# A change to a kernel

A Trainium2 kernel in raw Bass. Each change is traced through the code before it is run; then its result is given, and at the end why.

## The inputs

From the reference program:

~~~python
kernel_name = 'mk_seq_postln_d1_jaxref_r2_d9e247'
~~~

The reference program's inputs, by name, type and shape:

~~~text
L0_attn_x: float32 [4, 2048, 512]
L0_attn_time_maa_x: float32 [1, 1, 512]
L0_attn_time_maa_w: float32 [1, 1, 512]
L0_attn_time_maa_k: float32 [1, 1, 512]
L0_attn_time_maa_v: float32 [1, 1, 512]
L0_attn_time_maa_r: float32 [1, 1, 512]
L0_attn_time_maa_g: float32 [1, 1, 512]
L0_attn_maa_w1: float32 [512, 160]
L0_attn_maa_w2: float32 [5, 32, 512]
L0_attn_time_decay: float32 [1, 1, 512]
L0_attn_td_w1: float32 [512, 64]
L0_attn_td_w2: float32 [64, 512]
L0_attn_u: float32 [16, 32]
L0_attn_Wr: float32 [512, 512]
L0_attn_Wk: float32 [512, 512]
L0_attn_Wv: float32 [512, 512]
L0_attn_Wg: float32 [512, 512]
L0_attn_Wo: float32 [512, 512]
L0_attn_ln_g: float32 [512]
L0_attn_ln_b: float32 [512]
L0_ffn_W_fc: float32 [2048, 512]
L0_ffn_ln_w: float32 [2048]
L0_ffn_ln_b: float32 [2048]
L0_ffn_W_proj: float32 [512, 2048]
~~~

## The kernel

This version passes the check below. Parts that the changes do not touch are left out, as marked.

~~~python
from contextlib import ExitStack
import numpy as np
import concourse.bass as bass
from concourse import mybir
F32 = mybir.dt.float32
F16 = mybir.dt.float16
F32R = mybir.dt.float32r
U32 = mybir.dt.uint32
ALU = mybir.AluOpType
ACT = mybir.ActivationFunctionType
AX = mybir.AxisListType
B, T, C = 4, 2048, 512
HEADS, HD = 16, 32
HID = 2048
MIXR, DECR = 32, 64
CH = 64
COLS = B * CH
KC = C // 128
HPG = 128 // HD
MH = HID // 128
TILES = T // CH
PAIRS = B // 2
BLK = 32
GN_EPS = 1e-5 * 8 ** 2
LN_EPS = 1e-5
GAMMA_EPS = 1e-6
LEVELS = (2, 4, 8, 16)
MAA_X, MAA_W, MAA_K, MAA_V, MAA_R, MAA_G, DECAY, U, LN_G, LN_B = range(10)
NPAR = 10
# ... lines 30 to 36 stand in the diff
W_SEQ = [("l1_0", "dve"), ("l1_1", "dve"), ("l2", "dve"), ("l4", "dve"), ("l8", "dve"), ("l16", "dve"),
         ("l32_0", "act"), ("l32_1", "act"), ("xt0", "dve"), ("xt1", "dve")]
X_SEQ = [("kt0", "act"), ("kt1", "act"), ("kv0", "dve"), ("kv1", "dve")]
F_SEQ = [(f"{n}_{p}", e) for p in range(PAIRS)
         for n, e in (("fc0", "act"), ("fc1", "act"), ("fc2", "act"), ("fc3", "act"), ("pj", "product"), ("st", "stats"))]
F_BANKS = [0, 1, 0, 1, 0, 1, 1, 0, 1, 0, 1, 0]
RB_SEQ = {"l1_0": 0, "l1_1": 1, "l2": 0, "l4": 1, "l8": 0, "l16": 1, "l32": 0}
class Ring:
    def __init__(self, seq, depth, filled, emptied, before={}, banks=None):
# ... lines 46 to 48 left out
        self.before = before
        self.banks = banks or [i % depth for i in range(self.n)]
        assert self.n % depth == 0
    def bank(self, name):
        return self.banks[self.names.index(name)]
    def full(self, it, name):
        return it * self.n + self.names.index(name) + 1 + self.before.get("filled", 0)
    def read(self, it, name):
        i = self.names.index(name)
        return it * self.by.count(self.by[i]) + self.by[:i + 1].count(self.by[i]) + self.before.get(self.by[i], 0)
    def wait_free(self, eng, it, name, first):
# ... lines 60 to 63 left out
        before = self.names[i % self.n]
        eng.wait_ge(self.emptied[self.by[i % self.n]], self.read(it if i >= 0 else it - 1, before))
class FeedForward:
    def __init__(self, alone, normalise=None, tokens=None, up=None, stats=None, down=None, bias=None, finish=None, normed=None, stored=None, fold=None, moments=None, late_normed=None, late_stored=None, settled=None, late=None):
        self.alone, self.tokens, self.up, self.stats, self.down = alone, tokens, up, stats, down
        self.normalise, self.bias, self.finish, self.normed = normalise, bias, finish, normed
        self.late, self.stored, self.fold = late, stored, fold
        self.moments, self.late_normed, self.late_stored, self.settled = moments, late_normed, late_stored, settled
def rwkv_ffn_kernel(nc, x_ch, x_tok, w_all, w1, w2a, w2b, td1, td2, par, wfc, wpj, ffn_wb, c_f32, c_mask, out,
                    tiles=TILES):
    with ExitStack() as ctx:
        def sb(name, shape, dt=F32):
            return ctx.enter_context(nc.sbuf_tensor(name, shape, dt))
        def sem(name):
            return ctx.enter_context(nc.semaphore(name))
        WALL = sb("WALL", [128, 5, KC, C])
        W1 = sb("W1", [128, KC, 5 * MIXR])
# ... lines 81 to 83 left out
        PAR = sb("PAR", [128, KC, NPAR])
        WFC = sb("WFC", [128, KC, HID], F16)
        WPJ = sb("WPJ", [128, MH, C], F16)
        FWB = sb("FWB", [128, 2, MH])
        WSUM = sb("WSUM", [128, C])
        BSUM = sb("BSUM", [128, C])
        CF = sb("CF", [128, c_f32.shape[1]])
        CM = sb("CM", [128, c_mask.shape[1]], U32)
        o = 0
# ... lines 93 to 99 stand in the diff
        MINUS_HALF = CF[:, o:o + 1]; o += 1
        ARENA1 = sb("ARENA1", [128, 8192])
        ARENA2 = sb("ARENA2", [128, 6656])
        RB = [ARENA1[:, 2048 * i:2048 * (i + 1)].rearrange("p (c h t) -> p c h t", c=KC, h=HPG) for i in range(2)]
        AB = ARENA1[:, 4096:6144].rearrange("p (h t) -> p h t", h=HEADS)
# ... lines 105 to 107 left out
        TMA, TMH = K1[:, 0:COLS], K1[:, COLS:2 * COLS]
        TMB, TMBH = K1[0:MIXR, 2 * COLS:3 * COLS], K1[0:MIXR, 3 * COLS:4 * COLS]
        KT = ARENA1[:, 7168:8192].rearrange("p (q n) -> p q n", q=PAIRS)
        S = ARENA2[:, 0:512].rearrange("p (c b n) -> p c b n", b=B, c=KC)
        XF = [ARENA2[:, 512 + 1024 * i:1536 + 1024 * i] for i in range(2)]
        YSB, YSQ = XF
        KM = ARENA2[:, 2560:3584]
        RM = ARENA2[:, 3584:4608]
        XTOK = KM.rearrange("p (h c) -> p h c", h=PAIRS)
        D = ARENA2[:, 4608:5632]
        G = ARENA2[:, 5632:6656]
        XT = sb("XT", [128, KC * B, CH + 1])
        XX = sb("XX", [128, KC * B, CH])
        MTALL = sb("MT", [128, 5, COLS], F32R)
        MT = [MTALL[:, f, :] for f in range(5)]
        TZ = sb("TZ", [128, 128])[:, :]
        TOT = {1: D}
        for n in (2, 4, 8, 16, 32, 64):
            TOT[n] = sb(f"TOT{n}", [128, KC * COLS // n])[:, :]
        V = sb("V", [128, PAIRS, C])
        RS = sb("RS", [128, PAIRS, KC, HPG])
# ... lines 129 to 138 left out
        GR = sb("GR", [128, 2, 128])
# ... lines 140 to 155 left out
        psP = ctx.enter_context(nc.psum_tensor("psP", [128, 2, 512], F32))
        psW = ctx.enter_context(nc.psum_tensor("psW", [128, 2, 512], F32))
        psX = ctx.enter_context(nc.psum_tensor("psX", [128, 512], F32))
        psY = ctx.enter_context(nc.psum_tensor("psY", [128, 512], F32))
        psF = ctx.enter_context(nc.psum_tensor("psF", [128, 2, 512], F32))
        const_in, weights_in, values_in = sem("const_in"), sem("weights_in"), sem("values_in")
        raw_in = [sem(f"raw_in{k}") for k in range(8)]
        below_ready = sem("below_ready")
        xt_in, xtok_in, out_stored = sem("xt_in"), sem("xtok_in"), sem("out_stored")
        quantised = sem("quantised")
        su_dve, su_pe, su_pool = sem("setup_dve"), sem("setup_pe"), sem("setup_pool")
        p_full, p_act, p_dve = sem("p_full"), sem("p_read_act"), sem("p_read_dve")
        m_full, m_dve = sem("m_full"), sem("m_read_dve")
        w_full, w_act, w_dve = sem("w_full"), sem("w_read_act"), sem("w_read_dve")
        x_full, x_act, x_dve = sem("x_full"), sem("x_read_act"), sem("x_read_dve")
        tm_first, tm_ready, down_step = sem("tm_first"), sem("tm_ready"), sem("down_step")
        f_full, f_act = sem("f_full"), sem("f_read_act")
        f_stats, f_product = sem("f_read_stats"), sem("f_read_product")
        y_full, y_copied, y_squared = sem("y_full"), sem("y_copied"), sem("y_squared")
        xx_ready, xm_ready, xf_ready = sem("xx_ready"), sem("xm_ready"), sem("xf_ready")
        tm_rounded, mt_high, mt_low, w2_split = sem("tm_rounded"), sem("mt_high"), sem("mt_low"), sem("w2_split")
        gate_tanh, d_ready = sem("gate_tanh"), sem("d_ready")
        k1_even, k1_odd = sem("k1_even"), sem("k1_odd")
        rb_act, rb_dve = sem("rb_act"), sem("rb_dve")
        r_scaled, k_scaled, tot_ready = sem("r_scaled"), sem("k_scaled"), sem("tot_ready")
# ... lines 181 to 186 stand in the diff
        hhi_ready, hlo_ready, sums_added, sums_folded = sem("hhi_ready"), sem("hlo_ready"), sem("sums_added"), sem("sums_folded")
        root_taken = sem("root_taken")
        setup_step, st_step, o_step, out_ready = sem("setup_step"), sem("st_step"), sem("o_step"), sem("out_ready")
        P = Ring(P_SEQ, 2, p_full, {"act": p_act, "dve": p_dve})
        M = Ring(M_SEQ, 2, m_full, {"dve": m_dve, "tanh": tm_ready}, {"filled": 2, "dve": 2, "tanh": 2})
        M_BANKS = (psX, psY)
        W = Ring(W_SEQ, 2, w_full, {"act": w_act, "dve": w_dve})
        X = Ring(X_SEQ, 1, x_full, {"act": x_act, "dve": x_dve})
        F = Ring(F_SEQ, 2, f_full, {"act": f_act, "stats": f_stats, "product": f_product}, banks=F_BANKS)
        xprev, xcur = XT[:, :, 0:CH], XT[:, :, 1:CH + 1]
        def cc(buf, c):
            return buf[:, c * COLS:(c + 1) * COLS]
        def halves(buf, n):
            v = buf.rearrange("p (q two n) -> p q two n", two=2, n=n)
# ... lines 201 to 203 left out
        def rows(h):
            return slice(HD * h, HD * (h + 1))
        def level_queries(i, n, h):
            return (RB[i % 2][rows(h), :, h, :].rearrange("p c (q n) -> p c q n", n=n),
                    halves(RM[rows(h), :], n)[1].rearrange("p (c q) n -> p c q n", c=KC))
        NPL = len(LEVELS) + 2
# ... lines 210 to 263 left out
        def _(pe):
            pe.wait_ge(su_dve, 1)
            pe.wait_ge(const_in, 16 * 4)
            pe.matmul(psP[:, 0, 0:1], ONES, SC[:, 8:9], start=True, stop=True).then_inc(su_pe, 1)
            pe.wait_ge(su_dve, 2)
            pe.matmul(psP[:, 1, 0:1], ONES, SC[:, 9:10], start=True, stop=True).then_inc(su_pe, 1)
            pe.wait_ge(su_dve, 3)
            pe.transpose(psX[0:2, 0:128], SC[:, 10:12], IDENT).then_inc(su_pe, 1)
            pe.wait_ge(su_dve, 4)
            pe.matmul(psY[:, 0:1], ONES[0:2, :], SC[0:2, 14:15], start=True, stop=True)
            pe.matmul(psY[:, 1:2], ONES[0:2, :], SC[0:2, 15:16], start=True, stop=True).then_inc(su_pe, 1)
            def against_second(v):
                for m in range(MH):
                    for part, h in enumerate((VHI, VLO)):
                        mm = pe.matmul(psW[:, v, :], h[:, v, m:m + 1].broadcast_to([128, 128]), WPJ[:, m, :],
                                       start=(m == 0 and part == 0), stop=(m == MH - 1 and part == 1))
                mm.then_inc(su_pe, 1)
            pe.wait_ge(su_dve, 5)
            pe.wait_ge(quantised, 8)
# ... lines 283 to 295 stand in the diff
                pe.wait_ge(mt_low, 10 * (t + 1) + 2 * f + 2)
                lhs, rhs = W2S[:, f, :], MT[f]
                for g in range(2):
                    wait_free(f"{name}{g}")
                    for c in range(2):
                        mm = pe.matmul(M_BANKS[M.bank(f"{name}{g}")][:, COLS * c:COLS * (c + 1)],
# ... lines 302 to 307 stand in the diff
                    M.wait_free(pe, it, name, first)
                def channels(name, w, f, slot, groups=(0, 1)):
                    pe.wait_ge(xf_ready, 5 * it + f + 1)
                    for g in groups:
                        P.wait_free(pe, it, f"{name}{g}", first)
                        for c in range(2):
                            for k in range(KC):
                                mm = pe.matmul(psP[:, P.bank(f"{name}{g}"), COLS * c:COLS * (c + 1)],
                                               WALL[:, w, k, 128 * (2 * g + c):128 * (2 * g + c + 1)], cc(XF[slot], k),
                                               start=(k == 0), stop=(k == KC - 1))
                        mm.then_inc(p_full, 1)
# ... lines 319 to 321 left out
                for k in range(KC):
                    for h in range(2):
                        mm = pe.matmul(psP[DECR * h:DECR * (h + 1), P.bank("td1"), 0:128], TD1[:, k, :], cc(XF[1], k)[:, 128 * h:128 * (h + 1)],
                                       start=(k == 0), stop=(k == KC - 1), skip_group_check=True)
                mm.then_inc(p_full, 1)
# ... lines 327 to 329 left out
                pe.wait_ge(p_act, P.read(it, "td1"))
                for h in range(2):
                    P.wait_free(pe, it, f"td2{h}", first)
                for c in range(KC):
                    for h in range(2):
                        r = slice(DECR * h, DECR * (h + 1))
                        mm = pe.matmul(psP[:, P.bank(f"td2{h}"), 128 * c:128 * (c + 1)], TD2[r, 128 * c:128 * (c + 1)], TZ[r, :],
                                       start=True, stop=True)
                        if c == KC - 1:
                            mm.then_inc(p_full, 1)
# ... lines 340 to 346 left out
                for p in range(PAIRS):
                    P.wait_free(pe, it, f"v{p}", first)
                    for k in range(KC):
                        mm = pe.matmul(psP[:, P.bank(f"v{p}"), :], cc(XF[1], k)[:, 128 * p:128 * (p + 1)],
# ... lines 351 to 361 left out
                for p in range(PAIRS):
# ... lines 363 to 366 left out
                    for c in range(KC):
                        for q in range(4):
                            o = 128 * p + BLK * q
                            mm = pe.matmul(psW[BLK * q:BLK * (q + 1), W.bank(name), 128 * c:128 * (c + 1)],
# ... lines 371 to 376 left out
                for i, n in enumerate(LEVELS):
# ... lines 378 to 382 left out
                    for c in range(KC):
                        for q in range(8):
                            o = 256 * (q // 4) + 64 * c
                            mm = pe.matmul(psW[BLK * (q % 4):BLK * (q % 4 + 1), W.bank(name), o:o + 64],
# ... lines 387 to 395 left out
                for p in range(PAIRS):
                    name = f"l32_{p}"
                    W.wait_free(pe, it, name, first)
                    for c in range(KC):
                        for h in range(2):
                            b = 2 * p + h
                            mm = pe.matmul(psW[64 * h:64 * h + BLK, W.bank(name), 128 * c:128 * (c + 1)],
# ... lines 403 to 407 left out
                def keys(p):
                    X.wait_free(pe, it, f"kt{p}", first)
                    for c in range(KC):
                        mm = pe.transpose(psX[:, 128 * c:128 * (c + 1)], cc(KM, c)[:, 128 * p:128 * (p + 1)], IDENT)
                    mm.then_inc(x_full, 1)
                def from_state(p):
# ... lines 414 to 418 left out
                    for c in range(KC):
                        for h in range(2):
                            b = 2 * p + h
                            for g in range(HPG):
                                pe.matmul(psY[rows(g), 128 * c + CH * h:128 * c + CH * (h + 1)], S[rows(g), c, b, :],
                                          cc(RM, c)[rows(g), CH * b:CH * (b + 1)], start=(c == 0 and h == 0), stop=False,
                                          skip_group_check=True)
                def from_chunk(p):
# ... lines 427 to 430 left out
                    for c in range(KC):
                        for h in range(HPG):
                            mm = pe.matmul(psY[rows(h), 128 * c:128 * (c + 1)], V[:, p, 128 * c + HD * h:128 * c + HD * (h + 1)],
                                           AB[:, HPG * c + h, :], start=False, stop=True, skip_group_check=True)
                    mm.then_inc(y_full, 1)
                pe.wait_ge(m_dve, M.read(it, "mg1"))
                pe.wait_ge(k_scaled, NPL * it + 6)
                keys(0)
                pe.wait_ge(su_pool, 2)
                pe.wait_ge(r_scaled, NPL * it + 6)
                pe.wait_ge(p_act, P.read(it, "v1"))
# ... lines 442 to 444 left out
                if ffn:
                    ffn.up(1, 0)
                from_state(1)
                from_chunk(1)
                if ffn:
                    ffn.up(1, 1)
                def values(p):
                    for c in range(KC):
                        for h in range(2):
                            r = slice(CH * h, CH * (h + 1))
                            o = BLK * (PAIRS * c + p)
                            for g in range(HPG):
                                n = slice(128 * c + HD * g, 128 * c + HD * (g + 1))
                                mm = pe.matmul((psX, psY)[h][rows(g), o:o + HD], KT[r, p, n], V[r, p, n],
                                               start=True, stop=True, skip_group_check=True)
                            if p == PAIRS - 1 and c == KC - 1:
                                mm.then_inc(x_full, 1)
                pe.wait_ge(su_pool, 2)
                pe.wait_ge(x_act, X.read(it, "kt1"))
                pe.wait_ge(y_copied, 2 * it + 2)
                values(0)
                values(1)
                if ffn:
# ... lines 468 to 485 stand in the diff
                        for p in range(PAIRS):
                            mm = pe.transpose(psP[:, P.bank(f"rb{g}"), COLS * c + 128 * p:COLS * c + 128 * (p + 1)],
                                              RSX[:, p, 128 * (2 * g + c):128 * (2 * g + c + 1)], IDENT)
# ... lines 489 to 497 stand in the diff
                    for k in range(KC):
                        mm = pe.matmul(psP[:, P.bank(f"wo{p}"), :], cc(YSB, k)[:, 128 * p:128 * (p + 1)], WALL[:, W_O, k, :],
                                       start=(k == 0), stop=(k == KC - 1))
                    mm.then_inc(p_full, 1)
                    if p == 0:
# ... lines 503 to 505 left out
            def feed_forward(j, before):
                first = before is None
                def tokens():
                    for p in range(PAIRS):
                        pe.wait_ge(x1_ready, 2 * j + p + 1)
                        W.wait_free(pe, j, f"xt{p}", first)
                        for c in range(KC):
                            mm = pe.transpose(psW[:, W.bank(f"xt{p}"), 128 * c:128 * (c + 1)], X1[:, p, 128 * c:128 * (c + 1)], IDENT)
                        mm.then_inc(w_full, 1)
                def up(p, g):
                    if g == 0:
                        pe.wait_ge(w_dve, W.read(j, f"xt{p}"))
                    name = f"fc{g}_{p}"
                    F.wait_free(pe, j, name, first)
                    for m in range(4):
                        for k in range(KC):
                            for part, x in enumerate((XHI, XLO)):
                                mm = pe.matmul(psF[:, F.bank(name), 128 * m:128 * (m + 1)],
                                               WFC[:, k, 128 * (4 * g + m):128 * (4 * g + m + 1)], x[:, p, k, :],
                                               start=(k == 0 and part == 0), stop=(k == KC - 1 and part == 1))
                    mm.then_inc(f_full, 1)
                def stats(p):
                    pe.wait_ge(sums_folded, 2 * (PAIRS * j + p) + 2)
                    F.wait_free(pe, j, f"st_{p}", first)
                    for i in range(2):
                        mm = pe.matmul(psF[:, F.bank(f"st_{p}"), i:i + 1], GR[:, i, :], ONES[:, 0:1], start=True, stop=True)
                    mm.then_inc(f_full, 1)
                def down(j, p, part):
# ... lines 534 to 536 left out
                    for m in range(MH // 4 * part, MH // 4 * (part + 1)):
                        for h in (HHI, HLO):
                            mm = pe.matmul(psF[:, F.bank(f"pj_{p}"), :], h[:, m, :], WPJ[:, m, :],
                                           start=(m == 0 and h is HHI), stop=(m == MH - 1 and h is HLO))
                    mm.then_inc(f_full if part == 3 else down_step, 1)
                def alone():
                    late()
                    tokens()
                    for p in range(PAIRS):
                        for g in range(4):
                            up(p, g)
# ... lines 548 to 550 left out
                def late():
                    if not first:
                        down(before, 1, 3)
                return FeedForward(tokens=tokens, up=up, stats=stats, down=lambda p, part: down(j, p, part), late=late, alone=alone)
            over_tiles(pe, tile, feed_forward)
        @block.scalar
# ... lines 557 to 581 stand in the diff
                for g in range(2):
                    act.wait_ge(p_full, P.full(it, f"td2{g}"))
                    for k in range(KC):
                        e = act.activation(cc(D, k)[:, 128 * g:128 * (g + 1)], psP[:, P.bank(f"td2{g}"), 128 * k:128 * (k + 1)], ACT.Exp,
                                           bias=PAR[:, k, DECAY:DECAY + 1])
                    e.then_inc(p_act, 1)
                act.wait_ge(p_act, P.read(it, "td21"))
                act.activation(D, D, ACT.Exp, scale=-1.0).then_inc(d_ready, 1)
                if ffn:
                    ffn.tokens()
                if not first:
                    act.wait_ge(x_full, X.full(it - 1, "kv1"))
                    act.wait_ge(p_dve, P.read(it - 1, "wo1"))
                act.wait_ge(mt_low, 10 * (it + 1))
                for g in range(2):
                    act.wait_ge(p_full, P.full(it, f"k{g}"))
                    src = psP[:, P.bank(f"k{g}"), :]
                    copy(halves(K1[:, 512 * g:512 * (g + 1)], 1)[0], halves(src, 1)[0]).then_inc(k1_even, 1)
                    copy(KM[:, 512 * g:512 * (g + 1)], src).then_inc(p_act, 1)
                for p in range(PAIRS):
                    act.wait_ge(p_full, P.full(it, f"v{p}"))
                    if ffn and p == 0:
                        ffn.up(0, 0)
                    copy(V[:, p, :], psP[:, P.bank(f"v{p}"), :]).then_inc(p_act, 1)
                for g in range(2):
                    act.wait_ge(p_full, P.full(it, f"r{g}"))
                    if ffn and g == 0:
                        ffn.up(0, 1)
                    copy(RM[:, 512 * g:512 * (g + 1)], psP[:, P.bank(f"r{g}"), :]).then_inc(p_act, 1)
                act.wait_ge(p_act, P.read(it, "r1"))
                for p in range(PAIRS):
                    if not first:
                        act.wait_ge(w_full, W.full(it - 1, "l32_1" if p == 0 else "l16"))
# ... lines 615 to 626 left out
                for i, n in enumerate(LEVELS + (BLK,)):
                    act.wait_ge(r_scaled, NPL * it + i + 1)
                    act.wait_ge(w_full, W.full(it, W_SEQ[i][0]))
                    for h in range(HPG - 1):
                        dst, src = level_queries(i, n, h)
# ... lines 632 to 637 left out
                def matrices(p):
                    if not first or p:
                        act.wait_ge(y_full, 2 * it + p)
                    if p == 0:
                        act.wait_ge(w_dve, W.read(it, "l16"))
                    for q in range(3 if p else 4):
                        r = slice(BLK * q, BLK * (q + 1))
                        e = copy(AB[r, :, BLK * q:BLK * (q + 1)],
                                 A[r, 512 * p:512 * (p + 1)].rearrange("p (h t) -> p h t", h=HEADS))
                    e.then_inc(ab_diag, 1)
                    act.wait_ge(w_full, W.full(it, f"l32_{p}"))
                    for h in range(2):
                        r = slice(64 * h, 64 * h + BLK)
                        e = copy(AB[r, :, 64 * h + BLK:64 * h + 2 * BLK],
                                 psW[r, W.bank(f"l32_{p}"), :].rearrange("p (h t) -> p h t", h=HEADS))
                    e.then_inc(w_act, 1)
                def squares(p):
                    act.wait_ge(y_copied, 2 * it + p + 1)
                    act.activation(YSQ.rearrange("p (c t) -> p c t", c=KC)[:, :, 128 * p:128 * (p + 1)],
                                   YSB.rearrange("p (c t) -> p c t", c=KC)[:, :, 128 * p:128 * (p + 1)], ACT.Square).then_inc(y_squared, 1)
                matrices(0)
                for q in range(PAIRS):
                    act.wait_ge(x_full, X.full(it, f"kt{q}"))
                    copy(KT[:, q, :], psX[:, :]).then_inc(x_act, 1)
                matrices(1)
                squares(0)
                if ffn:
                    ffn.up(1, 0)
                squares(1)
                if ffn:
# ... lines 668 to 681 stand in the diff
                    for p in range(PAIRS):
                        act.wait_ge(w_full, W.full(j, f"xt{p}"))
                        copy(XHI[:, p, :, :], psW[:, W.bank(f"xt{p}"), :].rearrange("p (c t) -> p c t", c=KC)).then_inc(xhi_ready, 1)
                def up(p, g):
                    u = 4 * p + g
                    act.wait_ge(f_full, F.full(j, f"fc{g}_{p}"))
                    if u >= 2 or not first:
                        act.wait_ge(hlo_ready, 8 * j + u - 1)
                        act.wait_ge(sums_added, 3 * (PAIRS * j + p) + (-1, 0, 1, 1)[g])
                    act.activation(GG[:, u % 2, 0, :], psF[:, F.bank(f"fc{g}_{p}"), :], ACT.Gelu).then_inc(f_act, 1)
                    act.wait_ge(f_act, 8 * j + u + 1)
                    if p or not first:
                        if g == 3:
                            act.wait_ge(f_full, F.full(j if p else j - 1, f"pj_{1 - p}"))
                        else:
                            act.wait_ge(down_step, 6 * j + 3 * p - 2 + g)
                    for m in range(4):
                        k = 4 * g + m
                        e = act.activation(HHI[:, k, :], GG[:, u % 2, 0, 128 * m:128 * (m + 1)], ACT.Copy, scale=FWB[:, 0, k:k + 1])
                    e.then_inc(hhi_ready, 1)
                    act.activation(GG[:, u % 2, 1, :], GG[:, u % 2, 0, :], ACT.Square).then_inc(g_squared, 1)
# ... lines 703 to 710 left out
        def _(pool):
# ... lines 712 to 726 left out
            for i in range(3):
                if i:
                    pool.wait_ge(w2_split, 2 * i)
                w = W2S[:, 2 * i:min(2 * i + 2, 5), :]
                pool.tensor_copy(w, W2RAW[i]).then_inc(w2_split, 1)
# ... lines 732 to 741 stand in the diff
                pool.wait_ge(mt_low, 10 * (t + 1) + 10)
            pool.wait_ge(w2_split, 6)
            mix_low(-1)
            def inverse_root(v):
                return pool.tensor_tensor(v, v, MINUS_HALF.broadcast_to([128, v.shape[1]]), ALU.pow)
            def tile(it, first, ffn):
                pool.wait_ge(xt_in, 16 * (it + 1))
                for f, name in ((1, "mk1"), (2, "mv1"), (3, "mr1"), (4, "mg1")):
                    pool.wait_ge(m_dve, M.read(it, name))
                    v = XF[(f + 1) % 2].rearrange("p (q t) -> p q t", t=CH)
# ... lines 752 to 754 left out
                    if f == 3:
                        pool.wait_ge(p_act, P.read(it, "k1"))
                        pool.tensor_tensor(halves(K1, 1)[1].rearrange("p (c q) n -> p c (q n)", c=KC),
                                           halves(KM, 1)[1].rearrange("p (c q) n -> p c (q n)", c=KC),
                                           PAR[:, :, U:U + 1].broadcast_to([128, KC, COLS // 2]), ALU.mult).then_inc(k1_odd, 1)
# ... lines 760 to 768 left out
                pool.wait_ge(w_dve, W.read(it, "l16"))
                r = slice(BLK * 3, BLK * 4)
                pool.tensor_tensor(AB[r, :, BLK * 3:BLK * 4], A[r, 512:1024].rearrange("p (h t) -> p h t", h=HEADS),
                                   ONES[r, 0:BLK].unsqueeze(1).broadcast_to([BLK, HEADS, BLK]), ALU.mult).then_inc(ab_rest, 1)
                pool.wait_ge(ab_rest, it + 1)
                pool.wait_ge(tot_ready, NPL * it + 6)
                pool.wait_ge(y_full, 2 * it + 2)
                if not first:
                    pool.wait_ge(x_dve, X.read(it - 1, "kv1"))
# ... lines 778 to 788 left out
            def feed_forward(j, before):
                first = before is None
                def bias():
# ... lines 792 to 821 left out
        def _(dve):
# ... lines 823 to 906 left out
            def decay_input(t):
                mix(t, 0, "mw", None)
                dve.wait_ge(m_dve, M.read(t, "mw1"))
# ... lines 910 to 915 left out
            dve.tensor_scalar(BSUM[:, :], psW[:, 1, :], AMAX[:, 1:2], None, ALU.mult).then_inc(su_dve, 1)
            decay_input(-1)
            def tile(it, first, ffn):
                dve.wait_ge(tm_ready, M.read(it - 1, "w1b"))
# ... lines 920 to 928 left out
                if ffn:
                    ffn.late_normed()
                    ffn.up(0, 0)
                    ffn.late_stored()
                mix(it, 4, "mg", "v1")
                if ffn:
                    ffn.up(0, 1)
                def queries(i, n):
                    dve.wait_ge(r_scaled, NPL * it + i + 1)
# ... lines 938 to 966 stand in the diff
                        dve.wait_ge(w_full, W.full(it - 1, "l32_1" if p == 0 else "l16"))
                    for h in range(HPG):
                        e = dve.tensor_tensor(RB[p][rows(h), :, h, 0:128:2],
# ... lines 970 to 977 stand in the diff
                    dve.wait_ge(ab_diag, 2 * it)
                    dve.wait_ge(ab_rest, it)
                for p in range(PAIRS):
                    dve.wait_ge(w_full, W.full(it, f"l1_{p}"))
                    dve.tensor_tensor(A[:, 512 * p:512 * (p + 1)].rearrange("p (h t) -> p h t", t=BLK),
                                      psW[:, W.bank(f"l1_{p}"), :].rearrange("p (h t) -> p h t", t=BLK),
                                      MASK1.unsqueeze(1).broadcast_to([128, HEADS, BLK]), ALU.mult).then_inc(w_dve, 1)
                dve.wait_ge(w_dve, W.read(it, "l1_1"))
# ... lines 986 to 997 stand in the diff
                    mask = CM[:, 16 * i:16 * (i + 1)].rearrange("p (q n) -> p q n", n=n).unsqueeze(1).broadcast_to([128, 2 * HEADS, nq, n])
# ... lines 999 to 1007 stand in the diff
                if ffn:
                    ffn.finish()
                for g in range(2):
                    dve.wait_ge(gate_tanh, 2 * it + g + 1)
                    dve.scalar_tensor_tensor(out=G[:, 512 * g:512 * (g + 1)], in0=G[:, 512 * g:512 * (g + 1)], scalar=1.0,
                                             in1=psP[:, P.bank(f"g{g}"), :], op0=ALU.add, op1=ALU.mult).then_inc(p_dve, 1)
                def outputs(p):
                    dve.wait_ge(y_full, 2 * it + p + 1)
                    dve.tensor_copy(YSB.rearrange("p (c t) -> p c t", c=KC)[:, :, 128 * p:128 * (p + 1)],
                                    psY[:, :].rearrange("p (c t) -> p c t", c=KC)).then_inc(y_copied, 1)
                def state(h):
                    dve.wait_ge(x_full, X.full(it, f"kv{h}"))
                    dve.wait_ge(s_decayed, it + 1)
                    s = S.rearrange("p c (q two) n -> p (c q) two n", two=2)[:, :, h, :]
                    dve.tensor_tensor(s, s, (psX, psY)[h][:, 0:KC * PAIRS * HD].rearrange("p (k n) -> p k n", n=HD), ALU.add).then_inc(x_dve, 1)
                outputs(0)
                dve.wait_ge(m_dve, M.read(it, "mg1"))
# ... lines 1025 to 1028 left out
                if ffn:
                    ffn.up(1, 0)
                state(0)
                state(1)
                if ffn:
                    ffn.up(1, 1)
                if ffn:
# ... lines 1036 to 1044 stand in the diff
                                grow(RS[:, :, :, :].rearrange("p q c h -> p (q c h)"), HD)).then_inc(rs_inv, 1)
                dve.wait_ge(y_copied, 2 * it + 2)
                for g in range(2):
                    dve.wait_ge(p_full, P.full(it, f"rb{g}"))
                    v = YSB[:, 512 * g:512 * (g + 1)]
                    dve.tensor_tensor(v, v, psP[:, P.bank(f"rb{g}"), :], ALU.mult).then_inc(p_dve, 1)
                    dve.wait_ge(p_dve, P.read(it, f"rb{g}"))
                    for k in (2 * g, 2 * g + 1):
                        dve.tensor_scalar(cc(YSB, k), cc(YSB, k), PAR[:, k, LN_G:LN_G + 1], PAR[:, k, LN_B:LN_B + 1],
                                          ALU.mult, ALU.add).then_inc(y_affine, 1)
                dve.wait_ge(y_affine, KC * it + 4)
                dve.wait_ge(p_dve, P.read(it, "g1"))
                dve.tensor_tensor(YSB[:, 512:1024], YSB[:, 512:1024], G[:, 512:1024], ALU.mult).then_inc(z_ready, 1)
                if ffn:
                    ffn.up(1, 3)
# ... lines 1060 to 1065 left out
                for p in range(PAIRS):
                    dve.wait_ge(p_full, P.full(it, f"wo{p}"))
                    dve.tensor_tensor(X1[:, p, :], psP[:, P.bank(f"wo{p}"), :], XTOK[:, p, :], ALU.add).then_inc(p_dve, 1)
                    dve.wait_ge(p_dve, P.read(it, f"wo{p}"))
# ... lines 1070 to 1078 left out
            def feed_forward(j, before):
# ... lines 1080 to 1101 left out
                def up(p, g):
                    u = 4 * p + g
                    dve.wait_ge(hhi_ready, 8 * j + u + 1)
                    for m in range(4):
                        k = 4 * g + m
                        e = dve.scalar_tensor_tensor(out=HLO[:, k, :], in0=GG[:, u % 2, 0, 128 * m:128 * (m + 1)], scalar=FWB[:, 0, k:k + 1],
                                                     in1=HHI[:, k, :], op0=ALU.mult, op1=ALU.subtract)
                    e.then_inc(hlo_ready, 1)
                    if g:
                        add(p, g)
# ... lines 1112 to 1138 left out
                def normed(j, p):
                    dve.wait_ge(f_product, F.read(j, f"pj_{p}"))
# ... lines 1141 to 1146 left out
                def stored(j, p):
                    dve.wait_ge(root_taken, 2 * (PAIRS * j + p) + 2)
                    dve.tensor_scalar(OUT[:, p, :], OUT[:, p, :], FMV[:, p, 0:1], OSD[:, p:p + 1],
                                      ALU.subtract, ALU.mult).then_inc(out_ready, 1)
# ... lines 1151 to 1156 left out
                def alone():
# ... lines 1158 to 1163 left out
                    for p in range(PAIRS):
                        for g in range(4):
                            up(p, g)
# ... lines 1167 to 1170 left out
                return FeedForward(normalise=normalise, tokens=tokens, up=up, stats=stats, finish=lambda: finish(j, 0), normed=lambda: normed(j, 0),
                                   stored=lambda: stored(j, 0), fold=fold, moments=lambda: late(moments), late=lambda: late(product), late_normed=lambda: late(normed), late_stored=lambda: late(stored), alone=alone)
            over_tiles(dve, tile, feed_forward)
def _constants():
    p = np.arange(128)
# ... lines 1176 to 1182 stand in the diff
    f = np.concatenate([ident, blk, ones, head_mean, mask1, eps], 1).astype(np.float32)
    masks = []
    for n in LEVELS:
        r = np.arange(16)[None, :]
        masks.append((s // (2 * n) == r // n) & (s % (2 * n) < n))
    return f, np.concatenate(masks, 1).astype(np.uint32)
def kernel(**inputs):
    import concourse.bacc as _bacc
    from concourse.bass_utils import run_bass_kernel_spmd as _run
    g = {k.replace("L0_attn_", "a_").replace("L0_ffn_", "f_"): np.asarray(v) for k, v in inputs.items()}
# ... lines 1193 to 1195 left out
    padded = np.pad(x, ((0, 0), (1, 0), (0, 0)))
    cuts = np.stack([padded[:, i * CH:i * CH + CH + 1] for i in range(TILES)])
    cuts = np.concatenate([cuts, np.zeros_like(cuts[:1])])
    x_ch = cuts.reshape(TILES + 1, B, CH + 1, KC, 128).transpose(0, 4, 3, 1, 2).reshape(TILES + 1, 128, KC * B, CH + 1)
    x_tok = x.reshape(PAIRS, 2, TILES, CH, C).transpose(2, 1, 3, 0, 4).reshape(TILES, 128, PAIRS, C)
    w_all = np.stack([by_part(g[n].T) for n in ("a_Wr", "a_Wk", "a_Wv", "a_Wg", "a_Wo")], 1)
    par = np.stack([g[n].reshape(KC, 128).T for n in
# ... lines 1203 to 1221 left out
~~~

## The check

Each version is built for the chip and then run in the instruction-level simulator with its race detector on. The run must end, and the outputs must be finite and agree with the reference within bounds. A version can fail by a data race, a semaphore race, a deadlock, NaN or inf, wrong values, a read of memory that it has not written, or a refusal by the build. The simulator fills memory that was never written with NaN and refuses most reads of bytes that still belong to an earlier tile.

## Change 1, to the kernel above

~~~diff
--- before.py
+++ after.py
@@ -30,7 +30,7 @@
 MIX_PAR = (MAA_W, MAA_K, MAA_V, MAA_R, MAA_G)
 W_R, W_K, W_V, W_G, W_O = range(5)
 P_SEQ = [("td1", "act"), ("td20", "act"), ("td21", "act"), ("k0", "act"), ("k1", "act"), ("v0", "act"), ("v1", "act"),
-         ("r0", "act"), ("r1", "act"), ("g0", "dve"), ("g1", "dve"), ("var", "act"), ("rb0", "dve"), ("rb1", "dve"),
+         ("r0", "act"), ("r1", "act"), ("g0", "dve"), ("g1", "dve"), ("var", "dve"), ("rb0", "dve"), ("rb1", "dve"),
          ("wo0", "dve"), ("wo1", "dve")]
 M_SEQ = ([(f"{m}{g}", "dve") for m in ("mk", "mv", "mr", "mg") for g in range(2)]
          + [("w1a", "tanh"), ("w1b", "tanh"), ("mw0", "dve"), ("mw1", "dve")])
@@ -93,7 +93,7 @@
         IDENT = CF[:, o:o + 128]; o += 128
         BLKMASK = CF[:, o:o + 128]; o += 128
         ONES = CF[:, o:o + 128]; o += 128
-        HEAD_MEAN = CF[:, o:o + HPG]; o += HPG
+        HEAD_MEAN = CF[:, o:o + HD]; o += HD
         MASK1 = CF[:, o:o + BLK]; o += BLK
         EPS = CF[:, o:o + 2]; o += 2
         ZERO = CF[:, o:o + 1]; o += 1
@@ -181,6 +181,7 @@
         ab_diag, ab_rest = sem("ab_diag"), sem("ab_rest")
         s_decayed = sem("s_decayed")
         rs_inv, y_affine, z_ready = sem("rs_inv"), sem("y_affine"), sem("z_ready")
+        deviations, turned = sem("deviations"), sem("turned")
         bn_done, mv_ready, rstd_ready = sem("bn_done"), sem("mv_ready"), sem("rstd_ready")
         x1_ready, xhi_ready, x1_biased = sem("x1_ready"), sem("xhi_ready"), sem("x1_biased")
         g_squared = sem("g_squared")
@@ -283,13 +284,20 @@
             against_second(0)
             pe.wait_ge(weights_in, 16 * NWEIGHTS)
             pe.wait_ge(su_pool, 1)
-            def tanh_argument(ps, lo, n):
+            def tanh_argument(name):
+                ps = M_BANKS[M.bank(name)]
                 for k in range(KC):
-                    mm = pe.matmul(ps, W1[:, k, lo:lo + n], cc(XF[1], k), start=(k == 0), stop=(k == KC - 1))
+                    if name == "w1a":
+                        mm = pe.matmul(ps[:, 0:COLS], W1[:, k, 0:4 * MIXR], cc(XF[1], k), start=(k == 0), stop=(k == KC - 1))
+                    else:
+                        for q in range(4):
+                            mm = pe.matmul(ps[MIXR * q:MIXR * (q + 1), 0:CH], W1[:, k, 4 * MIXR:5 * MIXR],
+                                           cc(XF[1], k)[:, CH * q:CH * (q + 1)], start=(k == 0), stop=(k == KC - 1),
+                                           skip_group_check=True)
                 return mm
             pe.wait_ge(xm_ready, 1)
-            tanh_argument(psX[:, 0:COLS], 0, 4 * MIXR).then_inc(tm_first, 1)
-            tanh_argument(psY[0:MIXR, 0:COLS], 4 * MIXR, MIXR).then_inc(tm_first, 1)
+            tanh_argument("w1a").then_inc(tm_first, 1)
+            tanh_argument("w1b").then_inc(tm_first, 1)
             against_second(1)
             def mix(t, f, name, wait_free):
                 pe.wait_ge(mt_high, 5 * (t + 1) + f + 1)
@@ -302,6 +310,7 @@
                                        lhs[:, 128 * (2 * g + c):128 * (2 * g + c + 1)], rhs, start=True, stop=True)
                     mm.then_inc(m_full, 1)
             pe.wait_ge(w2_split, 6)
+            pe.wait_ge(tm_ready, 2)
             mix(-1, 0, "mw", lambda name: None)
             def tile(it, first, ffn):
                 def wait_free(name):
@@ -468,18 +477,21 @@
                     ffn.up(1, 2)
                 pe.wait_ge(y_squared, 2 * it + 2)
                 P.wait_free(pe, it, "var", first)
+                for c in range(KC):
+                    mm = pe.matmul(psP[HD * c:HD * (c + 1), P.bank("var"), 0:COLS], HEAD_MEAN, cc(YSQ, c),
+                                   start=True, stop=True, skip_group_check=True)
+                mm.then_inc(p_full, 1)
+                if ffn:
+                    ffn.up(1, 3)
+                pe.wait_ge(deviations, it + 1)
                 for p in range(PAIRS):
-                    for c in range(KC):
-                        o = HEADS * p + HPG * c
-                        mm = pe.matmul(psP[:, P.bank("var"), o:o + HPG], cc(YSQ, c)[:, 128 * p:128 * (p + 1)], HEAD_MEAN,
-                                       start=True, stop=True, skip_group_check=True)
-                mm.then_inc(p_full, 1)
-                if ffn:
-                    ffn.up(1, 3)
+                    mm = pe.transpose(psP[:, P.bank("var"), COLS + 128 * p:COLS + 128 * (p + 1)], D[:, 128 * p:128 * (p + 1)], IDENT)
+                mm.then_inc(turned, 1)
+                if ffn:
                     ffn.down(1, 0)
                     ffn.down(1, 1)
                     ffn.down(1, 2)
-                pe.wait_ge(rs_inv, 2 * it + 2)
+                pe.wait_ge(rs_inv, it + 1)
                 for g in range(2):
                     P.wait_free(pe, it, f"rb{g}", first)
                     for c in range(2):
@@ -489,9 +501,9 @@
                     mm.then_inc(p_full, 1)
                 pe.wait_ge(xm_ready, it + 2)
                 pe.wait_ge(x_dve, X.read(it, "kv1"))
-                for name, lo, n in (("w1a", 0, 4 * MIXR), ("w1b", 4 * MIXR, MIXR)):
+                for name in ("w1a", "w1b"):
                     wait_free(name)
-                    tanh_argument(M_BANKS[M.bank(name)][0:n, 0:COLS], lo, n).then_inc(m_full, 1)
+                    tanh_argument(name).then_inc(m_full, 1)
                 pe.wait_ge(z_ready, 2 * it + 2)
                 for p in range(PAIRS):
                     P.wait_free(pe, it, f"wo{p}", first)
@@ -557,25 +569,34 @@
         def _(act):
             def copy(o, i):
                 return act.activation(o, i, ACT.Copy)
-            def mix_high(t):
+            def high(t, f):
+                src = TMA[rows(f), :] if f < 4 else TMB
+                copy(MT[f][rows(0), :], src)
+                copy(MT[f][rows(2), :], src).then_inc(mt_high, 1)
+            def mix_high(t, arguments, n):
+                act.wait_ge(tm_ready, M.read(t, "w1a"))
+                copy(TMH.bitcast(F32R), TMA[:, :]).then_inc(tm_rounded, 1)
+                high(t, 0)
+                act.wait_ge(arguments, n)
+                ps = M_BANKS[M.bank("w1b")]
+                for q in range(4):
+                    e = act.activation(TMB[:, CH * q:CH * (q + 1)], ps[MIXR * q:MIXR * (q + 1), 0:CH], ACT.Tanh)
+                e.then_inc(tm_ready, 1)
+                for f in range(1, 4):
+                    high(t, f)
                 act.wait_ge(tm_ready, M.read(t, "w1b"))
-                copy(TMH.bitcast(F32R), TMA[:, :]).then_inc(tm_rounded, 1)
                 copy(TMBH.bitcast(F32R), TMB[:, :]).then_inc(tm_rounded, 1)
-                for f in range(5):
-                    src = TMA[rows(f), :] if f < 4 else TMB
-                    copy(MT[f][rows(0), :], src)
-                    copy(MT[f][rows(2), :], src).then_inc(mt_high, 1)
+                high(t, 4)
             act.wait_ge(su_dve, 6)
             act.wait_ge(su_pool, 2)
             act.wait_ge(tm_first, 1)
             act.activation(TMA[:, :], psX[:, 0:COLS], ACT.Tanh).then_inc(tm_ready, 1)
-            act.wait_ge(tm_first, 2)
-            act.activation(TMB[:, :], psY[0:MIXR, 0:COLS], ACT.Tanh).then_inc(tm_ready, 1)
-            mix_high(-1)
+            mix_high(-1, tm_first, 2)
             def tile(it, first, ffn):
                 act.wait_ge(p_full, P.full(it, "td1"))
                 act.activation(TZ[:, :], psP[:, P.bank("td1"), 0:128], ACT.Tanh).then_inc(p_act, 1)
                 if not first:
+                    act.wait_ge(turned, it)
                     act.wait_ge(tot_ready, NPL * it)
                     act.wait_ge(r_scaled, NPL * it)
                     act.wait_ge(k_scaled, NPL * it)
@@ -668,14 +689,11 @@
                     for g in range(1, 4):
                         ffn.up(1, g)
                 act.wait_ge(p_full, P.full(it, "var"))
-                act.activation(RS[:, :, :, :], psP[:, P.bank("var"), 0:PAIRS * HEADS].rearrange("p (q c h) -> p q c h", q=PAIRS, c=KC),
-                               ACT.Sqrt, bias=EPS[:, 0:1]).then_inc(p_act, 1)
+                act.activation(D[:, 0:COLS], psP[:, P.bank("var"), 0:COLS], ACT.Sqrt, bias=EPS[:, 0:1]).then_inc(deviations, 1)
                 act.wait_ge(m_full, M.full(it, "w1a"))
                 act.wait_ge(mt_low, 10 * (it + 1))
                 act.activation(TMA[:, :], M_BANKS[M.bank("w1a")][:, 0:COLS], ACT.Tanh).then_inc(tm_ready, 1)
-                act.wait_ge(m_full, M.full(it, "w1b"))
-                act.activation(TMB[:, :], M_BANKS[M.bank("w1b")][0:MIXR, 0:COLS], ACT.Tanh).then_inc(tm_ready, 1)
-                mix_high(it)
+                mix_high(it, m_full, M.full(it, "w1b"))
             def feed_forward(j, before):
                 first = before is None
                 def tokens():
@@ -732,10 +750,12 @@
                 pool.wait_ge(w2_split, 2 * i + 1)
                 pool.tensor_tensor(w[64:128, :, :], W2RAW[i][64:128, :, :], w[64:128, :, :].bitcast(F32), ALU.subtract).then_inc(w2_split, 1)
             def mix_low(t):
-                pool.wait_ge(tm_rounded, 2 * t + 4)
+                pool.wait_ge(tm_rounded, 2 * t + 3)
                 for n in range(10):
                     if n:
                         pool.wait_ge(mt_low, 10 * (t + 1) + n)
+                    if n == 8:
+                        pool.wait_ge(tm_rounded, 2 * t + 4)
                     f = n // 2
                     whole, high = (TMA[rows(f), :], TMH[rows(f), :]) if f < 4 else (TMB, TMBH)
                     pool.tensor_tensor(MT[f][rows(1 + 2 * (n % 2)), :], whole, high, ALU.subtract).then_inc(mt_low, 1)
@@ -938,29 +958,31 @@
                     dve.wait_ge(w_full, W.full(it, W_SEQ[i][0]))
                     dst, src = level_queries(i, n, HPG - 1)
                     dve.tensor_copy(dst, src).then_inc(rb_dve, 1)
-                def scale(i, n):
-                    scale_right(i, n)
-                    scale_left(i, n)
+                def totals():
+                    for i in range(NPL):
+                        t = TOT[2 ** i].rearrange("p (q two) -> p two q", two=2)
+                        if i:
+                            dve.wait_ge(tot_ready, NPL * it + i)
+                        dve.tensor_tensor(TOT[2 ** (i + 1)], t[:, 0, :], t[:, 1, :], ALU.mult).then_inc(tot_ready, 1)
                 def scale_right(i, n):
                     tl = TOT[n].rearrange("p (q two) -> p two q", two=2)[:, 0, :]
                     right = halves(RM, n)[1]
                     dve.wait_ge(rb_act, 7 * it + i + 2)
                     dve.wait_ge(rb_dve, 7 * it + i + 2)
+                    if i:
+                        dve.wait_ge(r_scaled, NPL * it + i)
                     dve.tensor_tensor(right, right, grow(tl, n), ALU.mult).then_inc(r_scaled, 1)
-                    if 0 < i < NPL - 1:
-                        queries(i, 2 * n)
                 def scale_left(i, n):
-                    tl, tr = TOT[n].rearrange("p (q two) -> p two q", two=2)[:, 0, :], TOT[n].rearrange("p (q two) -> p two q", two=2)[:, 1, :]
+                    tr = TOT[n].rearrange("p (q two) -> p two q", two=2)[:, 1, :]
                     if i == 0:
                         dve.wait_ge(k1_odd, it + 1)
                     else:
                         dve.wait_ge(w_full, W.full(it, f"l{n}" if n < 32 else "l32_1"))
+                        dve.wait_ge(k_scaled, NPL * it + i)
                     left = halves(KM, n)[0]
                     dve.tensor_tensor(left, left, grow(tr, n), ALU.mult).then_inc(k_scaled, 1)
-                    dve.tensor_tensor(TOT[2 * n], tl, tr, ALU.mult).then_inc(tot_ready, 1)
-                    dve.wait_ge(tot_ready, NPL * it + i + 1)
-                    dve.wait_ge(r_scaled, NPL * it + i + 1)
-                    dve.wait_ge(k_scaled, NPL * it + i + 1)
+                dve.wait_ge(d_ready, it + 1)
+                totals()
                 dve.wait_ge(p_act, P.read(it, "r1"))
                 for p in range(PAIRS):
                     if not first:
@@ -970,8 +992,9 @@
                                                RM[rows(h), :].rearrange("p (c t) -> p c t", c=KC)[:, :, 128 * p:128 * (p + 1):2],
                                                PAR[rows(h), :, U:U + 1].broadcast_to([HD, KC, 64]), ALU.mult)
                     e.then_inc(rb_dve, 1)
-                dve.wait_ge(d_ready, it + 1)
-                scale(0, 1)
+                dve.wait_ge(tot_ready, NPL * it + 6)
+                scale_right(0, 1)
+                scale_left(0, 1)
                 queries(0, 2)
                 if not first:
                     dve.wait_ge(p_dve, P.read(it - 1, "rb1"))
@@ -986,12 +1009,14 @@
                 if ffn:
                     ffn.up(0, 2)
                 scale_right(1, 2)
+                queries(1, 4)
                 if ffn:
                     ffn.up(0, 3)
                 for i, n in enumerate(LEVELS):
-                    if i:
-                        scale_right(i + 1, n)
+                    scale_right(i + 2, 2 * n)
                     scale_left(i + 1, n)
+                    if i + 2 < NPL - 1:
+                        queries(i + 2, 4 * n)
                     av = A.rearrange("p (h q two n) -> p h q two n", two=2, n=n, h=2 * HEADS)[:, :, :, 1, :]
                     nq = 16 // n
                     data = psW[:, W.bank(f"l{n}"), :].rearrange("p (h q n) -> p h q n", h=2 * HEADS, n=n)
@@ -999,9 +1024,8 @@
                     after_wait(i)
                     dve.copy_predicated(av, mask, data).then_inc(w_dve, 1)
                     dve.wait_ge(w_dve, W.read(it, f"l{n}"))
-                    if ffn and n == 2:
+                    if ffn and n == 4:
                         ffn.fold(0, 0)
-                scale_right(5, 32)
                 if ffn:
                     ffn.fold(0, 1)
                 scale_left(5, 32)
@@ -1036,9 +1060,9 @@
                     ffn.up(1, 2)
                 dve.wait_ge(p_full, P.full(it, "var"))
                 mixed_by_x(it + 1)
-                dve.wait_ge(p_act, P.read(it, "var"))
-                dve.reciprocal(RS[:, :, :, :], RS[:, :, :, :]).then_inc(rs_inv, 1)
-                dve.wait_ge(rs_inv, 2 * it + 1)
+                dve.wait_ge(turned, it + 1)
+                dve.reciprocal(RS[:, :, :, :], psP[:, P.bank("var"), COLS:2 * COLS].rearrange("p (q c h) -> p q c h", q=PAIRS, c=KC)[:, :, :, 0:HPG]).then_inc(p_dve, 1)
+                dve.wait_ge(p_dve, P.read(it, "var"))
                 dve.wait_ge(ab_diag, 2 * it + 2)
                 dve.wait_ge(ab_rest, it + 1)
                 dve.tensor_copy(RSX.rearrange("p q (h j) -> p (q h) j", j=HD),
@@ -1176,7 +1200,7 @@
     ident = np.eye(128)
     blk = (p[:, None] // HD == p[None, :] // HD) * 1.0
     ones = np.ones((128, 128))
-    head_mean = (p[:, None] // HD == np.arange(HPG)[None, :]) / HD
+    head_mean = (p[:, None] // HD == np.arange(HD)[None, :]) / HD
     s, t = p[:, None] % BLK, np.arange(BLK)[None, :]
     mask1 = ((s == t) | ((s % 2 == 0) & (t == s + 1))) * 1.0
     eps = np.tile(np.array([[GN_EPS, LN_EPS, 0.0, -0.5]]), (128, 1))
~~~

### Trace

1. Hunks in order.
- P_SEQ: `var` moves from reader act to dve.
- HEAD_MEAN widens from 4 to 32 columns of CF; `_constants` widens too.
- New semaphores `deviations` and `turned`.
- PE `tanh_argument`: w1b is split over four 32-partition strips of psY. `tm_ready >= 2` is added before `mix(-1,...)`.
- PE `var`: four matmuls into psP columns 0:256, then two transposes of D into 256:512. The `rs_inv` count drops to one per tile.
- ACT: `mix_high` is reordered around w1b; a `turned` wait is added; Sqrt now goes to D.
- Pool `mix_low`: waits in two steps.
- DVE: `totals()` is taken out first, the scale order changes, `fold(0,0)` moves to n == 4, and reciprocal reads psP.

2. Ring counts. `P.by` now has 9 act entries and 7 dve entries. ACT's var activation no longer increments p_act. DVE's reciprocal increments p_dve between g1 and rb0, matching the sequence, so `P.read(it,"var")` = 7it+3. The rb0, rb1, wo0 and wo1 reads are 4..7. The printed waits all go through `P.read`. Literal counts in omitted lines cannot be checked.

3. Variance layout. var has index 11, so bank 1. Its previous occupant is g0 (index 9), guarded by `P.wait_free`. Output strip c is partitions 32c..32c+31 by 256 tokens. lhsT is [128,32], with column j equal to 1/32 where p//32 == j, and zero for j of 4 or more. All 128 partitions are written, and the unused rows give sqrt(eps), which is finite. Transpose p gives row = token, column = 32c+j. The rearrange of 256 columns with q=2, c=4 leaves h=32, and `[:, :, :, 0:HPG]` selects j<4. That is RS[token,q,c,h] exactly as before, shape [128,2,4,4] on both sides. VectorE may read PSUM fp32, and there is one tensor input.

4. Can PE and ACT or DVE meet in psP bank 1? PE's transposes wait `deviations >= it+1`, which is ACT's completed read. DVE reads after `turned >= it+1`. rb1, next in bank 1, waits for var's p_dve, and `rs_inv >= it+1` comes later still. The four strips start in different quadrants, each with its own `start=True`, and nothing accumulates across them. The bank is never shared in time.

5. D as a buffer for deviations. Its DVE readers are `totals` at i=0, `scale_right(0)` and `scale_left(0)`. ACT's Sqrt follows p_full var, which follows y_squared, hence y_full, before which PE waited `r_scaled` and `k_scaled` 6it+6. k_scaled 6 follows totals in DVE's waited chain (`tot_ready, NPL * it + 6`). Next tile: Exp into D waits `turned >= it`. After tile 0, turned is 1 and tile 1 waits for 1. Closed on both sides. Aliases of D in omitted declarations are not visible.

6. RS and RSX. DVE now both writes and reads RS. The copy follows `dve.wait_ge(p_dve, P.read(it, "var"))`, so the read-after-write is covered. The next tile's overwrite follows DVE's p_full waits on rb, which follow rs_inv. One rs_inv per tile against PE's it+1 agrees.

7. Is there a circular wait around `turned`? DVE waits for turned, PE for deviations, ACT for p_full var after its `ffn.up(1,1..3)`. ACT's up(1,3) needs fc3_1, and PE issues `ffn.up(1,3)` before the deviations wait. It also needs hlo_ready 8j+6, DVE's u=5, which is up(1,1), and sums_added 3(2j+1)+1, an add with g=1. Both precede DVE's var wait. ACT's up(1,2) needs u=4, also earlier. PE's down(1,2) comes after the transposes and would need up(1,2), which DVE runs before var. No cycle.

8. w1b matmuls. For k=0..3 and q=0..3 the output is `ps[32q:32q+32, 0:64]`, the weights W1 columns 128:160, the moving operand tokens 64q..64q+63. Do the interleaved open groups clear each other? The Trainium skill on PSUM gives first_mm's zero region as bank × written quadrants, so strips are independent. q=3, k=3 is last, so the increment covers all. ACT reads strip q into TMB columns 64q, the right token order. Only the fourth tanh increments tm_ready.

9. tm_ready values. `M.read(-1,"w1a")` = -2+1+2 = 1 and w1b gives 2. For tile 0 they are 3 and 4. ACT waits 1 before TMH and high(0), and 2 before TMBH and high(4). High(1..3) use only TMA. mt_high still rises in order f=0..4.

10. Pool: for t=-1 it waits tm_rounded 1 for n=0..7 and 2 at n=8, where f=4 first reads TMB and TMBH. For t=0 these are 3 and 4. Correct.

11. psY hazard. PE's `mix(-1,...)` writes psX and psY. mt_high 1 now no longer implies that w1b was read, but `pe.wait_ge(tm_ready, 2)` does. In tiles mw1 (index 11) waits for w1b (index 9) through tanh. MT overwrites now start after w1a rather than w1b. PE's reads of MT[1..4] are issued before w1a, and matmuls complete in program order by the skill's tensor engine page. MT[0] was last read in the previous tile.

12. Totals: six products, TOT[1] to TOT[64], each after the first waiting tot_ready 6it+i. The overwrite of TOT[64] must follow Pool's decay read, and DVE's `state` waited s_decayed in the previous tile. Later scales wait tot_ready 6it+6. Pool's decay is still held by y_full.

13. Scale loop. RB counts start at 2, queries(0) makes 3. scale_right(1) waits 3, queries(1,4) makes 4.
- i=0: scale_right(2,4) waits 4; scale_left(1,2) waits l2; queries(2,8) waits r_scaled 3 and l2, making 5.
- i=1: right(3,8) waits 5, left(2,4) waits l4, queries(3,16) makes 6.
- i=2: right(4,16), left(3,8), queries(4,32) makes 7.
- i=3: right(5,32) waits 7, left(4,16); no query, since 5 < 5 is false.

Then left(5,32). That is six of each kind with the right widths. r_scaled and k_scaled waits order the in-place updates.

14. Does PE progress in that loop? l4 needs k_scaled 2 and bank 1 freed by l1_1; l8 needs l2's copy_predicated, finished at i=0 before left(3,8) asks for l8 at i=2. l16 needs l4's, finished at i=1. RB[0] is rewritten by queries(2) only after l2, RB[1] by queries(3) only after l4. ACT's queries wait the same values. PE's own level waits are omitted.

15. fold(0,0) now follows n=4. `stats` waits for both folds, and fold(0,1) was already after l16, so the later first fold delays no PE wait that is printed. fold's body is omitted.

16. Space: CF grows by 28 floats, 112 bytes; the total cannot be formed. EPS and later offsets follow `o`.

17. Nothing printed breaks ordering, values or operand rules. The riskiest new access is the reuse of D for deviations, closed by `act.wait_ge(turned, it)` on one side and PE's scaled waits on the other. Next is psY under `mix(-1)`, closed by the tm_ready wait. The remaining risk lies in omitted lines holding aliases or literal counts. A pass is forecast.

Verdict before the run: it passes the check (chance of passing: 86 in 100).

### Result

The version passed the check.

## Why change 1 passed

A near version failed with a data race:

~~~text
PsumBankConflict: PSUM bank conflict (core 0): PE WRITE(psY) and the earlier Activation READ(psY) both use PSUM bank 5, partitions 0-31, and nothing orders them: the earlier instruction is Activation instruction #11 and engine PE is only synchronized with Activation instructions through #4.
Prior Instruction I-3268 : ACT Activation wait:S[tm_first]>=2 out=[dt.float32@ARENA1_set+7680:[[8192, 32], [1, 64]]] in=[dt.float32@psY_set:[[512, 32], [1, 64]], 0, 1, 0] func=ActivationFunctionType.Tanh 
[cut]
~~~

From that version to this one:

~~~diff
--- before.py
+++ after.py
@@ -311,4 +311,5 @@
                     mm.then_inc(m_full, 1)
             pe.wait_ge(w2_split, 6)
+            pe.wait_ge(tm_ready, 2)
             mix(-1, 0, "mw", lambda name: None)
             def tile(it, first, ffn):
@@ -573,14 +574,15 @@
                 copy(MT[f][rows(0), :], src)
                 copy(MT[f][rows(2), :], src).then_inc(mt_high, 1)
-            def mix_high(t):
+            def mix_high(t, arguments, n):
                 act.wait_ge(tm_ready, M.read(t, "w1a"))
                 copy(TMH.bitcast(F32R), TMA[:, :]).then_inc(tm_rounded, 1)
-                for f in range(4):
-                    high(t, f)
-            def last_tanh(t):
+                high(t, 0)
+                act.wait_ge(arguments, n)
                 ps = M_BANKS[M.bank("w1b")]
                 for q in range(4):
                     e = act.activation(TMB[:, CH * q:CH * (q + 1)], ps[MIXR * q:MIXR * (q + 1), 0:CH], ACT.Tanh)
                 e.then_inc(tm_ready, 1)
+                for f in range(1, 4):
+                    high(t, f)
                 act.wait_ge(tm_ready, M.read(t, "w1b"))
                 copy(TMBH.bitcast(F32R), TMB[:, :]).then_inc(tm_rounded, 1)
@@ -590,7 +592,5 @@
             act.wait_ge(tm_first, 1)
             act.activation(TMA[:, :], psX[:, 0:COLS], ACT.Tanh).then_inc(tm_ready, 1)
-            mix_high(-1)
-            act.wait_ge(tm_first, 2)
-            last_tanh(-1)
+            mix_high(-1, tm_first, 2)
             def tile(it, first, ffn):
                 act.wait_ge(p_full, P.full(it, "td1"))
@@ -694,7 +694,5 @@
                 act.wait_ge(mt_low, 10 * (it + 1))
                 act.activation(TMA[:, :], M_BANKS[M.bank("w1a")][:, 0:COLS], ACT.Tanh).then_inc(tm_ready, 1)
-                mix_high(it)
-                act.wait_ge(m_full, M.full(it, "w1b"))
-                last_tanh(it)
+                mix_high(it, m_full, M.full(it, "w1b"))
             def feed_forward(j, before):
                 first = before is None
~~~

The easiest place to break was psY during setup. Before the change `mix_high` waited for `M.read(t, "w1b")`, which is 2 at t = -1, ahead of every `mt_high` increment. PE's `mt_high >= 1` therefore implied that w1b had been read. Now `high(t, 0)` comes before the four w1b tanhs, so that wait covers only the work before them. `mix(-1, 0, "mw", lambda name: None)` has an empty slot wait, and mw1 (index 11, depth 2) writes psY. The line that keeps it right is `pe.wait_ge(tm_ready, 2)`, since `tm_ready` reaches 2 only on the last strip's tanh.

The near version lacks it. Its message has PE synchronized through Activation #4: one TMA tanh, one TMH copy and two copies of `high(t, 0)`. Six copies for f = 1..3 follow, then #11, the first strip's tanh, which waits `tm_first >= 2`. Bank 5, partitions 0-31, matches q = 0. The new order alone would only move that tanh to #5, still past #4.

The rule is printed in the message and stands in the Trainium skill's PSUM page: two engines on one bank and quadrant must be ordered. Inside tiles `M.wait_free` does that through the "tanh" entry.

On a chip. No chip run of this version is shown, and a pass in the simulator leaves that open.

The trace in hindsight. The forecast was right. Step 11 decided it: it saw that `mt_high` 1 "no longer implies that w1b was read" and named the `tm_ready` wait. The closing step ranked D's reuse above psY as riskiest; the near version's failure shows psY was the sharper place. The pass settles, for the simulator only, the doubts over hidden literal counts and aliases of D. Steps 2, 5, 14 and 15 leaned on left-out lines, and step 12 on Pool's decay read, which is not printed.

To carry over. When a producer is changed to signal before its last PSUM read, check each wait on that signal that used to cover the read, above all in setup calls whose slot wait is empty.
